# Rescheduling of the hidden-quantisation steps (magnitude, sum, round, clip) on the Scalar and Vector engines, with one plan table per block kind and an unrolled block loop on the Vector engine

A Trainium2 kernel in raw Bass, reviewed for correctness before it was run.

## The reference

~~~python
import numpy as np
import jax
import jax.numpy as jnp
def _softmax(x, axis=-1):
    return jax.nn.softmax(x, axis=axis)
def _gelu(x):
    return jax.nn.gelu(x, approximate=True)
def _silu(x):
    return jax.nn.silu(x)
def _sigmoid(x):
    return jax.nn.sigmoid(x)
def _layernorm(x, axis=-1, eps=1e-05):
    m = jnp.mean(x, axis=axis, keepdims=True)
    v = jnp.var(x, axis=axis, keepdims=True)
    return (x - m) / jnp.sqrt(v + eps)
def _scatter_add(tgt, idx, src, axis=0):
    return tgt.at[idx].add(src)
def _segment_sum(src, seg, n):
    return jax.ops.segment_sum(src, seg, n)
kernel_name = 'mk_adaln_ffn_d1_seqx_r8_2f0212'
def setup_inputs(seed: int=0):
    np.random.seed(seed)
    _w = jnp.asarray
    def _rec_inputs():
        import jax
        import jax.numpy as jnp
        _rk = jax.random.key(seed)
        x = -0.0003929 + 0.9999 * jax.random.normal(jax.random.fold_in(_rk, 1), (128, 32, 512), jnp.float32)
        _lenS = 32 - jax.random.randint(jax.random.fold_in(_rk, 7), (128,), 0, max(1, 32 // 4) + 1, jnp.int32)
        _lenS2 = 32 - jax.random.randint(jax.random.fold_in(_rk, 8), (128,), 0, max(1, 32 // 4) + 1, jnp.int32)
        itok_B_78_3631 = jax.random.randint(jax.random.fold_in(_rk, 11), (128,), 78, 454, jnp.int32)
        return (x, itok_B_78_3631)
    x, itok_B_78_3631 = _rec_inputs()
    def _L0_cond_setup():
        import math
        import jax, jax.numpy as jnp
        import numpy as np
        B, H, N, L = (16, 32, 64, 512)
        DT_MIN, DT_MAX = (0.001, 0.1)
        def _get_kernel(log_dt, C, log_A_real, A_imag, length):
            dt = jnp.exp(log_dt)
            Cc = C[..., 0] + 1j * C[..., 1]
            A = -jnp.exp(log_A_real) + 1j * A_imag
            dtA = A * dt[:, None]
            Ct = Cc * (jnp.exp(dtA) - 1.0) / A
            P = dtA[:, :, None] * jnp.arange(length, dtype=jnp.float32)
            K = 2.0 * jnp.einsum('hn,hnl->hl', Ct, jnp.exp(P)).real
            return K
        key = jax.random.key(seed)
        ks = jax.random.split(key, 5)
        u = jax.random.normal(ks[0], (B, H, L), dtype=jnp.float32)
        log_dt = jax.random.uniform(ks[1], (H,), dtype=jnp.float32) * (math.log(DT_MAX) - math.log(DT_MIN)) + math.log(DT_MIN)
        C = jax.random.normal(ks[2], (H, N, 2), dtype=jnp.float32)
        log_A_real = jnp.log(0.5 * jnp.ones((H, N), dtype=jnp.float32))
        A_imag = math.pi * jnp.broadcast_to(jnp.arange(N, dtype=jnp.float32), (H, N))
        D = jax.random.normal(ks[3], (H,), dtype=jnp.float32)
        length = jax.random.randint(ks[4], (B,), 1, L + 1, dtype=jnp.int32)
        return {'u': u, 'log_dt': log_dt, 'C': C, 'log_A_real': log_A_real, 'A_imag': A_imag, 'D': D, 'length': length}
    _L0_cond_all = _L0_cond_setup()
    _L0_cond_in = {k: v for k, v in _L0_cond_all.items() if k in ('log_dt', 'C', 'log_A_real', 'A_imag', 'D')}
    del _L0_cond_all
    def _L0_ffn_setup():
        import jax, jax.numpy as jnp
        import numpy as np
        _FP8_MAX = 448.0
        def _quantize_fp8(w):
            scale = jnp.maximum(jnp.max(jnp.abs(w)).astype(jnp.float32) / _FP8_MAX, 1e-12)
            w_q = (w / scale).astype(jnp.float8_e4m3fn).astype(jnp.float32)
            return (w_q, scale)
        def _fake_quant_fp8_linear(x, w_q, in_scale, w_scale):
            x_q = jnp.clip(x / in_scale, -_FP8_MAX, _FP8_MAX)
            x_dq = x_q.astype(jnp.float8_e4m3fn).astype(jnp.float32) * in_scale
            w_dq = w_q * w_scale
            return jnp.einsum('bsh,ih->bsi', x_dq, w_dq)
        key = jax.random.key(seed)
        k_x, k_g, k_u, k_d = jax.random.split(key, 4)
        B, S, H, I = (4, 256, 512, 1376)
        x = jax.random.normal(k_x, (B, S, H), dtype=jnp.float32)
        gate = jax.random.normal(k_g, (I, H), dtype=jnp.float32) * 0.05
        up = jax.random.normal(k_u, (I, H), dtype=jnp.float32) * 0.05
        down = jax.random.normal(k_d, (H, I), dtype=jnp.float32) * 0.05
        gate_w, gate_w_scale = _quantize_fp8(gate)
        up_w, up_w_scale = _quantize_fp8(up)
        down_w, down_w_scale = _quantize_fp8(down)
        one = jnp.float32(1.0)
        return {'x': x, 'gate_w': gate_w, 'up_w': up_w, 'down_w': down_w, 'gate_w_scale': gate_w_scale, 'up_w_scale': up_w_scale, 'down_w_scale': down_w_scale, 'gate_in_scale': one, 'up_in_scale': one, 'down_in_scale': one}
    _L0_ffn_all = _L0_ffn_setup()
    _L0_ffn_in = {k: v for k, v in _L0_ffn_all.items() if k in ('gate_w', 'up_w', 'down_w', 'gate_w_scale', 'up_w_scale', 'down_w_scale', 'gate_in_scale', 'up_in_scale', 'down_in_scale')}
    del _L0_ffn_all
    return {'x': x, 'itok_B_78_3631': itok_B_78_3631, 'L0_cond_log_dt': _L0_cond_in['log_dt'], 'L0_cond_C': _L0_cond_in['C'], 'L0_cond_log_A_real': _L0_cond_in['log_A_real'], 'L0_cond_A_imag': _L0_cond_in['A_imag'], 'L0_cond_D': _L0_cond_in['D'], 'L0_ffn_gate_w': _L0_ffn_in['gate_w'], 'L0_ffn_up_w': _L0_ffn_in['up_w'], 'L0_ffn_down_w': _L0_ffn_in['down_w'], 'L0_ffn_gate_w_scale': _L0_ffn_in['gate_w_scale'], 'L0_ffn_up_w_scale': _L0_ffn_in['up_w_scale'], 'L0_ffn_down_w_scale': _L0_ffn_in['down_w_scale'], 'L0_ffn_gate_in_scale': _L0_ffn_in['gate_in_scale'], 'L0_ffn_up_in_scale': _L0_ffn_in['up_in_scale'], 'L0_ffn_down_in_scale': _L0_ffn_in['down_in_scale']}
def reference(x, itok_B_78_3631, L0_cond_log_dt, L0_cond_C, L0_cond_log_A_real, L0_cond_A_imag, L0_cond_D, L0_ffn_gate_w, L0_ffn_up_w, L0_ffn_down_w, L0_ffn_gate_w_scale, L0_ffn_up_w_scale, L0_ffn_down_w_scale, L0_ffn_gate_in_scale, L0_ffn_up_in_scale, L0_ffn_down_in_scale):
    import jax
    import jax.numpy as jnp
    def _L0_cond_ref(u, log_dt, C, log_A_real, A_imag, D, length):
        import math
        import jax, jax.numpy as jnp
        import numpy as np
        B, H, N, L = (16, 32, 64, 512)
        DT_MIN, DT_MAX = (0.001, 0.1)
        def _get_kernel(log_dt, C, log_A_real, A_imag, length):
            dt = jnp.exp(log_dt)
            Cc = C[..., 0] + 1j * C[..., 1]
            A = -jnp.exp(log_A_real) + 1j * A_imag
            dtA = A * dt[:, None]
            Ct = Cc * (jnp.exp(dtA) - 1.0) / A
            P = dtA[:, :, None] * jnp.arange(length, dtype=jnp.float32)
            K = 2.0 * jnp.einsum('hn,hnl->hl', Ct, jnp.exp(P)).real
            return K
        Bq, Hq, Lq = u.shape
        K = _get_kernel(log_dt, C, log_A_real, A_imag, Lq)
        n = 2 * Lq
        kf = jnp.fft.rfft(K, n=n)
        uf = jnp.fft.rfft(u, n=n)
        y = jnp.fft.irfft(uf * kf[None], n=n)[..., :Lq]
        y = y + u * D[:, None]
        mask = (jnp.arange(Lq)[None, :] < length[:, None]).astype(u.dtype)
        return y * mask[:, None, :]
    def _L0_ffn_ref(x, gate_w, up_w, down_w, gate_w_scale, up_w_scale, down_w_scale, gate_in_scale, up_in_scale, down_in_scale):
        import jax, jax.numpy as jnp
        import numpy as np
        _FP8_MAX = 448.0
        def _quantize_fp8(w):
            scale = jnp.maximum(jnp.max(jnp.abs(w)).astype(jnp.float32) / _FP8_MAX, 1e-12)
            w_q = (w / scale).astype(jnp.float8_e4m3fn).astype(jnp.float32)
            return (w_q, scale)
        def _fake_quant_fp8_linear(x, w_q, in_scale, w_scale):
            x_q = jnp.clip(x / in_scale, -_FP8_MAX, _FP8_MAX)
            x_dq = x_q.astype(jnp.float8_e4m3fn).astype(jnp.float32) * in_scale
            w_dq = w_q * w_scale
            return jnp.einsum('bsh,ih->bsi', x_dq, w_dq)
        gate_out = _fake_quant_fp8_linear(x, gate_w, gate_in_scale, gate_w_scale)
        up_out = _fake_quant_fp8_linear(x, up_w, up_in_scale, up_w_scale)
        hidden = jax.nn.silu(gate_out) * up_out
        return _fake_quant_fp8_linear(hidden, down_w, down_in_scale, down_w_scale)
    x = x + _L0_ffn_ref(_L0_cond_ref(x, L0_cond_log_dt, L0_cond_C, L0_cond_log_A_real, L0_cond_A_imag, L0_cond_D, itok_B_78_3631), L0_ffn_gate_w, L0_ffn_up_w, L0_ffn_down_w, L0_ffn_gate_w_scale, L0_ffn_up_w_scale, L0_ffn_down_w_scale, L0_ffn_gate_in_scale, L0_ffn_up_in_scale, L0_ffn_down_in_scale)
    return x
_drawn_inputs = setup_inputs
def setup_inputs(seed=0):
    import zlib
    import numpy as np
    out = dict(_drawn_inputs(seed))
    spreads = {'L0_cond_log_A_real': (-0.6931471824645996, 0.2)}
    factors = {}
    for name, (base, spread) in spreads.items():
        noise = np.random.default_rng([zlib.crc32(name.encode()), seed]).standard_normal(out[name].shape)
        drawn = base * np.exp(spread * noise) if base else spread * noise
        out[name] = jnp.asarray(drawn.astype(out[name].dtype))
    for name, factor in factors.items():
        out[name] = (out[name] * factor).astype(out[name].dtype)
    return out
~~~

## The kernel before

This version passed the check below.

Parts that the change does not touch are left out, as marked.

~~~python
from contextlib import ExitStack
import math
import numpy as np
import concourse.bass as bass
from concourse import mybir
F32 = mybir.dt.float32
F32R = mybir.dt.float32r
BF16 = mybir.dt.bfloat16
I32 = mybir.dt.int32
ALU = mybir.AluOpType
ACT = mybir.ActivationFunctionType
P = 128
B, C, L = 128, 32, 512
N = 64
I = 1376
HB = 4
NBLK = C // HB
TOK = HB * B
LB = L // P
CH = -(-I // P)
TAIL = I - (CH - 1) * P
PAIRS = (CH + 1) // 2
KA, KB = 16, 32
ANGLE, DECAY, SIN, SIN_HALF = 13, 14, 3, 7
M = KB + KA
JC = C // 2
FIRST = 2
LATE = JC - FIRST
LEN0, UNIT, STEPS = M + 1, M + 1 + 4, M + 1 + 4 + KA
CONSTS = STEPS + M
PADK = P - 1
ROW = 640
K_GROUPS = [slice(0, FIRST), slice(FIRST, 6), slice(6, JC)]
WARM = (3, 14)
EARLY, MIDDLE = 2 * P, 5 * P
READ = 1
EMPTY = 2
UP20 = 2.0 ** 20
DOWN20 = 2.0 ** -20
FLOOR = 1.5 * 2.0 ** -6
TOP = 448.0 * 2.0 ** -20
MAGIC = 1.5 * 2.0 ** 23
# ... lines 43 to 46 left out
TURN = 6.283185
PI2_1 = 6.28125
PI2_2 = 2 * math.pi - PI2_1
PI_IN = 3.1415925
def width(c):
    return P if c < CH - 1 else TAIL
def pair_rows(e):
    return (P, 2) if e < PAIRS - 1 else (TAIL, 1)
def adaln_ffn_kernel(nc, xT, xn, params, scales, unit, stepped, wg_d, wu_d, wd_d, out):
    kpad = nc.dram_tensor("kpad_scratch", (C, ROW), F32, kind="Internal")
    toep_d = bass.AP(kpad, 0, [[HB * ROW, NBLK], [1, P], [ROW, HB], [1, L]])
    with ExitStack() as ctx:
        def sb(name, shape, dt=F32):
            return ctx.enter_context(nc.sbuf_tensor(name, shape, dt))
        def sem(name):
            return ctx.enter_context(nc.semaphore(name))
        def bank(name):
            return ctx.enter_context(nc.psum_tensor(name, [P, 512], F32))
# ... lines 65 to 69 left out
        wu = sb("wu", [P, LB, I], BF16)
        wd = sb("wd", [P, CH, L], BF16)
        prm = sb("prm", [P, 6 * JC + CONSTS])
        sl = sb("sl", [P, 6 + B])
# ... lines 74 to 78 left out
        R_GATE, R_UP, S_GATE, S_UP, S_DOWN, R_DOWN, T_UP, D_GATE, D_UP = range(9)
# ... lines 80 to 92 left out
        ht = [sb(f"ht{i}", [P, 2, TOK]) for i in range(2)]
        hq = [sb(f"hq{i}", [P, CH, TOK], BF16) for i in range(2)]
        def inside(tile, lo, *shape):
            flat = tile[:].rearrange("p a b -> p (a b)")
            flat = flat if flat.dtype == F32 else flat.bitcast(F32)
            flat = flat[:, lo:lo + math.prod(shape)]
            if len(shape) == 3:
# ... lines 100 to 135 left out
        def at_least(eng, s, v):
            if not (isinstance(v, int) and v <= 0):
                eng.wait_ge(s, v)
        def k_in_bank(i, half):
# ... lines 140 to 148 left out
        def last_bank(t, cols):
            return gate_ps[0] if cols.start else (y_ps[0], y_ps[1], down_ps[0], down_ps[1])[t]
        block = ctx.enter_context(nc.Block())
        @block.sync
        def _(sp):
# ... lines 154 to 192 left out
            copy_x(1, 1)
            with sp.Fori(0, (NBLK - 4) // 2) as j:
                for par in range(2):
                    at_least(sp, added[par], 16 * (j + 1))
# ... lines 197 to 207 left out
        def _(pool):
# ... lines 209 to 218 left out
            pool.wait_ge(toep_first[2 * HB - 1], 16)
            pool.dma_start(wd[:, 0:CH - 1, :],
                           wd_d[0:(CH - 1) * P, :].rearrange("(k p) n -> p k n", p=P)).then_inc(down_in, 16)
            pool.dma_start(wd[0:TAIL, CH - 1, :], wd_d[(CH - 1) * P:I, :]).then_inc(down_in, 16)
            def add_to_x(g, par, half):
                at_least(pool, out_done, EMPTY + HB * (g + 1))
                at_least(pool, copied[par], 16 * (half + 1))
                pool.dma_start(out[:, bass.ts(g, HB), :], res[par][:], accum_op=ALU.add).then_inc(added[par], 16)
            add_to_x(0, 0, 0)
            with pool.Fori(0, (NBLK - 4) // 2) as j:
                add_to_x(2 * j + 1, 1, j)
                add_to_x(2 * j + 2, 0, j + 1)
# ... lines 231 to 235 left out
        def _(act):
# ... lines 237 to 250 left out
                nc.scalar.activation(whole[:, js], turns[:, js], ACT.Abs).then_inc(abs_turns_ready, 1)
                nc.scalar.activation(wave[:, js, 1], turns[:, js], ACT.Sin, scale=-TURN)
                act.wait_ge(abs_turns_ready, i + 1)
                nc.scalar.activation(wave[:, js, 0], whole[:, js], ACT.Sin, bias=cst[:, M:M + 1],
                                     scale=-TURN).then_inc(wave_ready, 1)
            def copy_k(i):
                for half in range(2):
                    act.wait_ge(k_ready, 2 * i + half + 1)
                    nc.scalar.copy(rows_of_k(i, half), k_in_bank(i, half)).then_inc(k_copied, 1)
            waves(0)
            for part in range(2):
                act.wait_ge(dec_arg_ready, part + 1)
                nc.scalar.activation(dec[:, late_half(part)], arg_in_bank(part), ACT.Exp).then_inc(dec_ready, 1)
            act.wait_ge(fac_ready, 1)
            nc.scalar.activation(sil[0][:, 0:1], fac[:, 0:1], ACT.Silu)
            copy_k(0)
            waves(1)
            waves(2)
            copy_k(1)
            def scale_y(g, h):
                m = HB * g + h
                q = h % 2
                at_least(act, ym_done, m + 1)
                at_least(act, yt_done, m - 1)
                nc.scalar.activation(yv[q][:, 0, :], ym[q][:], ACT.Copy, scale=fac[:, D_GATE:D_GATE + 1])
                nc.scalar.activation(yv[q][:, 1, :], ym[q][:], ACT.Copy, scale=fac[:, D_UP:D_UP + 1])
            def magnitude_y(g, h):
                m = HB * g + h
                q = h % 2
                at_least(act, yr_done, m - 1)
                gate = nc.scalar.activation(yc[q][:, 0, :], ym[q][:], ACT.Abs, scale=fac[:, R_GATE:R_GATE + 1])
                if isinstance(m, int) and m == 0:
                    gate.then_inc(yc_first, 1)
                nc.scalar.activation(yc[q][:, 1, :], ym[q][:], ACT.Abs,
                                     scale=fac[:, R_UP:R_UP + 1]).then_inc(yscaled, 1)
            def abs_prod(m, e, n):
                w, k = pair_rows(e)
                at_least(act, prod_done, n)
                at_least(act, hr_done, m - 1)
                nc.scalar.activation(hc[e % 2][0:w, 0:k], hv[e % 2][0:w, 0:k], ACT.Abs, scale=UP20).then_inc(abs_ready, 1)
            def down_scaled(g, par, half, t):
                if t == 0:
                    at_least(act, copied[par], 16 * (half + 1))
                at_least(act, down_ready, READ + HB * g + t + 1)
                nc.scalar.activation(res[par][:, t, :], down_ps[t % 2][:], ACT.Copy,
                                     scale=fac[:, S_DOWN:S_DOWN + 1]).then_inc(out_done, 1)
            def slots(g, par, half, first, ahead):
                for c in range(CH):
                    n = CH * g + c
                    b = (par + c) % 2
                    w = width(c)
                    at_least(act, gate_ready, n + 1)
                    at_least(act, prod_done, n - 1)
                    nc.scalar.activation(sil[b][0:w, :], gate_ps[b][0:w, :], ACT.Silu,
                                         scale=fac[0:w, S_GATE:S_GATE + 1]).then_inc(silu_done, 1)
                    if c in OUT_SLOTS[:-1] and not first:
                        down_scaled(g - 1, 1 - par, half, OUT_SLOTS.index(c))
                    if c and c % 2 == 0:
                        abs_prod(PAIRS * g + c // 2 - 1, c // 2 - 1, n)
                    if ahead and c in MAGNITUDE_PLAN and not (first and MAGNITUDE_PLAN[c][1] == 0):
                        magnitude_y(g + 1, MAGNITUDE_PLAN[c][1])
                    if ahead and c in SCALE_PLAN and not (first and SCALE_PLAN[c][1] == 0):
                        scale_y(g + 1, SCALE_PLAN[c][1])
                    if c == 0 and not first:
                        abs_prod(PAIRS * g - 1, PAIRS - 1, n)
                    if c == OUT_SLOTS[-1] and not first:
                        down_scaled(g - 1, 1 - par, half, HB - 1)
            act.wait_ge(scales_ready, 1)
            for h in range(HB):
                if h:
                    scale_y(0, h)
                else:
                    act.wait_ge(ym_done, 1)
                magnitude_y(0, h)
            copy_k(2)
            scale_y(1, 0)
            magnitude_y(1, 0)
            slots(0, 0, None, True, 2)
            with act.Fori(0, (NBLK - 4) // 2) as j:
                slots(2 * j + 1, 1, j, False, 2)
                slots(2 * j + 2, 0, j, False, 2)
            slots(NBLK - 3, 1, NBLK // 2 - 2, False, 2)
            slots(NBLK - 2, 0, NBLK // 2 - 2, False, 1)
            slots(NBLK - 1, 1, NBLK // 2 - 1, False, 0)
            abs_prod(PAIRS * NBLK - 1, PAIRS - 1, CH * NBLK)
        @block.tensor
        def _(pe):
            pe.wait_ge(params_in, 16)
            def k_of(i):
                js = K_GROUPS[i]
                pe.wait_ge(g_ready, i + 1)
                for j in range(js.start, js.stop):
                    for t in range(2):
                        for half, rows in enumerate(halves):
                            nc.tensor.matmul(k_in_bank(i, half)[:, j - js.start], gk[rows, j, t],
                                             wave[rows, j, t, 0:KB], start=(j == js.start and t == 0), stop=False)
                for half in range(2):
                    row = slice(N * half, N * half + 1)
                    nc.tensor.matmul(k_in_bank(i, half)[:, :, 0], cst[row, UNIT:UNIT + KA], dsk[row, js],
                                     start=False, stop=True).then_inc(k_ready, 1)
            def warm(count):
                for n in range(count):
                    nc.tensor.matmul(y_ps[n % 2][:], wg[:, 0, 0:P], wg[:, 0:2, 0:EARLY], start=True, stop=True)
            pe.wait_ge(unit_in, 32)
            pe.wait_ge(decay_ready, 1)
            nc.tensor.matmul(y_ps[0][0:LATE, 0:P], sm[:, DECAY, FIRST:], one_by_one[:, 0], start=True,
                             stop=True).then_inc(turned_ready, 1)
            pe.wait_ge(turned_copied, 1)
            for part in range(2):
                js = slice(part * LATE // 2, (part + 1) * LATE // 2)
                nc.tensor.matmul(arg_in_bank(part), decay_t[:, 0], by_step[:, js], start=True,
                                 stop=True).then_inc(dec_arg_ready, 1)
            for n in range(WARM[0]):
                nc.tensor.matmul(y_ps[n % 2][:, 0:6 * JC + CONSTS], prm[:, 0:P], prm[:], start=True, stop=True)
            k_of(0)
            pe.wait_ge(gate_in, 16)
            warm(WARM[1])
            k_of(1)
            def conv(g, par, half, h, distances):
                m = HB * g + h
                if distances[0] == 0:
                    if isinstance(m, int) and m < 2 * HB:
                        pe.wait_ge(toep_first[m], 16)
                    elif h == 0:
                        at_least(pe, conv_in[par], 16 * half)
                    if h == 0:
                        at_least(pe, xt_in[par], 16 * (half + 1))
                    at_least(pe, ym_done, m - 1)
                for d in distances:
                    last = nc.tensor.matmul(y_ps[h % 2][:, d * P:L], toep[par][:, h, d * P:(d + 1) * P],
                                            xt[par][:, h, 0:L - d * P], start=(d == 0), stop=(d == 2))
                if d == 2:
                    last.then_inc(y_ready, 1)
            def down_part(g, par, c):
                for t, k in DOWN_ORDER[HB * c:HB * (c + 1)]:
                    w = width(k)
                    if t == 0:
                        at_least(pe, hq_ready, PAIRS * g + k // 2 + 1)
                    if k == 0:
                        at_least(pe, out_done, EMPTY + HB * g + t - 1)
                    mm = nc.tensor.matmul(down_ps[t % 2][:], hq[par][0:w, k, t * P:(t + 1) * P],
                                          wd[0:w, k, :], start=(k == 0), stop=(k == CH - 1))
                    if k == CH - 1:
                        mm.then_inc(down_ready, 1)
            def by_channel(h):
                pe.wait_ge(yq_ready, h + 1)
                cols = slice(h * B, (h + 1) * B)
                for c in range(2):
                    for ps, wt, version, ready in ((gate_ps, wg, 0, gate_ready), (up_ps, wu, 1, up_ready)):
# ... lines 400 to 402 left out
                        if h == HB - 1:
                            mm.then_inc(ready, 1)
            def beside(g, par, half, c, down, ahead):
                for step, h, distances in CONV_PLAN.get(c, ()):
                    if step <= ahead and (down or (step, h) != (1, 1)):
                        conv(g + step, (par + step) % 2, half + (1 if step == 2 else par), h, distances)
                if down:
                    down_part(g - 1, 1 - par, c)
            def slots(g, par, half, down, ahead):
                for c in range(CH):
                    n = CH * g + c
                    b = (par + c) % 2
                    w = width(c)
                    if not (isinstance(n, int) and n < 2):
                        if c * P == MIDDLE and not down:
                            pe.wait_ge(weights_in, 32)
                        at_least(pe, silu_done, n - 1)
                        at_least(pe, prod_done, n - 1)
                        for lo, hi in (((0, HB - 1), (HB - 1, HB)) if c == 0 else ((0, HB),)):
                            if c == 0 and hi == HB:
                                beside(g, par, half, c, down, ahead)
                            if c == 0:
                                at_least(pe, yq_ready, HB * g + hi)
                            cols = slice(lo * B, hi * B)
                            for ps, wt, version, ready in ((gate_ps, wg, 0, gate_ready), (up_ps, wu, 1, up_ready)):
# ... lines 428 to 430 left out
                                if hi == HB:
                                    mm.then_inc(ready, 1)
                    if c or not down:
                        beside(g, par, half, c, down, ahead)
            for h in range(HB):
                conv(0, 0, 0, h, [0, 1, 3, 2])
# ... lines 437 to 445 left out
            pe.wait_ge(middle_in, 32)
            slots(0, 0, 0, False, 2)
            pe.wait_ge(k_copied, 2 * len(K_GROUPS))
            pe.wait_ge(down_in, 32)
            with pe.Fori(0, (NBLK - 4) // 2) as j:
                slots(2 * j + 1, 1, j, True, 2)
                slots(2 * j + 2, 0, j + 1, True, 2)
            slots(NBLK - 3, 1, (NBLK - 3) // 2, True, 2)
            slots(NBLK - 2, 0, (NBLK - 2) // 2, True, 1)
            slots(NBLK - 1, 1, None, True, 0)
            full = slice(0, L)
            for t, chunks, cols in ((0, range(6), full), (1, range(6), full), (0, range(6, 8), full), (1, range(6, 8), full),
                                    (2, range(6), full), (0, range(8, CH), full), (1, range(8, CH), full),
                                    (2, range(6, CH), full), (3, range(CH), slice(0, L // 2)),
                                    (3, range(CH), slice(L // 2, L))):
                for k in chunks:
                    w = width(k)
                    if t == 0:
                        pe.wait_ge(hq_ready, PAIRS * (NBLK - 1) + k // 2 + 1)
                    if t >= 2 and k == 0:
                        pe.wait_ge(out_done, EMPTY + HB * (NBLK - 1) + t - 3)
                    mm = nc.tensor.matmul(last_bank(t, cols)[:, cols], hq[1][0:w, k, t * P:(t + 1) * P],
                                          wd[0:w, k, cols], start=(k == 0), stop=(k == CH - 1))
                    if k == CH - 1:
                        mm.then_inc(down_ready, 1)
        @block.vector
        def _(dve):
# ... lines 473 to 478 left out
            def after(tag):
                dve.wait_ge(chain, tag)
            def link(ins):
                after(did(ins))
# ... lines 483 to 488 left out
            v.memset(fac[:], 0.0).then_inc(out_done, EMPTY)
            dve.wait_ge(params_in, 16)
            pr = prm[:, 0:5 * JC].rearrange("p (f h) -> p f h", f=5)
            ai, cc = pr[:, 2:3, :], pr[:, 3:5, :]
# ... lines 493 to 507 left out
            after(e)
            e = did(v.tensor_scalar(ek, ek, MAGIC, None, ALU.subtract))
            after(e)
            e = did(v.scalar_tensor_tensor(er, ek, -LN2_HI, ex, ALU.mult, ALU.add))
# ... lines 512 to 514 left out
            after(e)
            e = did(v.tensor_scalar(eq, er, 1.0 / math.factorial(7), None, ALU.mult))
            dve.wait_ge(scales_in, 16)
            v.reciprocal(f(R_GATE), sc(0))
            after(e)
# ... lines 520 to 535 left out
            v.tensor_tensor(f(S_UP), f(T_UP), f(R_DOWN), ALU.mult)
            v.tensor_scalar(f(D_GATE), f(R_GATE), DOWN20, None, ALU.mult)
            after(e)
            e = did(v.scalar_tensor_tensor(s(8, 2), eq, 1.0, two_k, ALU.add, ALU.mult))
            v.tensor_scalar(f(D_UP), f(R_UP), DOWN20, None, ALU.mult).then_inc(fac_ready, 1)
            after(e)
            v.scalar_tensor_tensor(decay, ar, -1.0, dt, ALU.mult, ALU.mult).then_inc(decay_ready, 1)
            a = did(v.tensor_tensor(s(15), ai, dt, ALU.mult))
            v.tensor_tensor(s(16), ai, dt, ALU.mult)
            after(a)
            a = did(v.tensor_scalar(s(17), s(15), float(KB), None, ALU.mult))
            dve.wait_ge(decay_ready, 1)
            b = did(v.tensor_scalar(x, decay, -87.0, None, ALU.max))
            def in_steps(ap):
                return ap.rearrange("p j (t m) -> p j t m", m=KA)
# ... lines 551 to 559 left out
            after(a)
            a = did(v.tensor_scalar(kt, kt, MAGIC, None, ALU.subtract))
            after(b)
            b = did(v.tensor_scalar(kx, kx, MAGIC, None, ALU.subtract))
            after(a)
            a = did(v.scalar_tensor_tensor(r, kt, -PI2_1, thetas, ALU.mult, ALU.add))
# ... lines 566 to 575 left out
            after(b)
            b = did(v.tensor_scalar(qx, rx, 1.0 / math.factorial(7), None, ALU.mult))
            after(a)
            a = did(v.tensor_scalar(whole[:, js], turns[:, js], MAGIC, MAGIC, ALU.add, ALU.subtract))
# ... lines 580 to 599 left out
            b = did(v.tensor_tensor(qx, qx, two_x, ALU.mult))
            v.tensor_scalar(less, two_x, -1.0, None, ALU.add)
            v.tensor_tensor(gre, s(30), s(31), ALU.subtract)
            c = did(v.tensor_tensor(gim, s(29), s(32), ALU.add))
            after(c)
            b = did(v.tensor_tensor(expm1, qx, less, ALU.add))
            dve.wait_ge(sines_ready, 1)
            a = did(v.scalar_tensor_tensor(sr, s(SIN_HALF), -2.0, s(SIN_HALF), ALU.mult, ALU.mult))
            after(b)
            b = did(v.tensor_scalar(expx, expm1, 1.0, None, ALU.add))
            c = did(v.tensor_tensor(g, g, both(norm), ALU.mult))
            after(b)
# ... lines 612 to 625 left out
            def g_of(i):
                js = K_GROUPS[i]
                n = js.stop - js.start
                dve.wait_ge(wave_ready, i + 1)
                dve.wait_ge(dec_ready, FIRST if i == 0 else FIRST + 2)
                after(a)
                w = did(v.tensor_tensor(wave[:, js], wave[:, js],
# ... lines 633 to 642 left out
            w = did(v.tensor_tensor(in_steps(turns[:, js]), tau_by_j(js), steps(js), ALU.mult))
            last = did(v.tensor_copy(lenf[:], leni))
            after(w)
            w = did(v.tensor_scalar(whole[:, js], turns[:, js], MAGIC, MAGIC, ALU.add, ALU.subtract))
            after(last)
            v.tensor_scalar(mask[:, 0, :], lenf[:], cst[:, LEN0:LEN0 + 1], None, ALU.is_gt)
            after(w)
            v.tensor_tensor(turns[:, js], turns[:, js], whole[:, js], ALU.subtract).then_inc(turns_ready, 1)
            js = K_GROUPS[2]
            w = did(v.tensor_tensor(in_steps(turns[:, js]), tau_by_j(js), steps(js), ALU.mult))
            v.tensor_scalar(mask[:, 1, :], lenf[:], cst[:, LEN0 + 1:LEN0 + 2], None, ALU.is_gt)
            after(w)
            w = did(v.tensor_scalar(whole[:, js], turns[:, js], MAGIC, MAGIC, ALU.add, ALU.subtract))
            v.tensor_scalar(mask[:, 2, :], lenf[:], cst[:, LEN0 + 2:LEN0 + 3], None, ALU.is_gt)
            after(w)
            v.tensor_tensor(turns[:, js], turns[:, js], whole[:, js], ALU.subtract).then_inc(turns_ready, 1)
            v.tensor_scalar(mask[:, 3, :], lenf[:], cst[:, LEN0 + 3:LEN0 + 4], None, ALU.is_gt).then_inc(scales_ready, 1)
            g_of(1)
            g_of(2)
            dve.wait_ge(scales_ready, 1)
            def mask_y(g, h):
                m = HB * g + h
                q = h % 2
                at_least(dve, y_ready, m + 1)
                at_least(dve, yscaled, m - 1)
                v.tensor_tensor(ym[q][:], y_ps[q][:], mask[:].rearrange("p k b -> p (k b)"),
                                ALU.mult).then_inc(ym_done, 1)
            def sum_y(g, h):
                m = HB * g + h
                q = h % 2
                at_least(dve, yscaled, m + 1)
                v.scalar_tensor_tensor(yt[q][:], yc[q][:], FLOOR, yv[q][:], ALU.max, ALU.add).then_inc(yt_done, 1)
            def yq_of(par, h):
                return yq[par][:, :, :, h * B:(h + 1) * B].rearrange("p v k b -> p (v k) b")
            def round_y(g, par, h):
                m = HB * g + h
                q = h % 2
                at_least(dve, yt_done, m + 1)
                at_least(dve, up_ready, CH * (g - 1))
                v.scalar_tensor_tensor(yq_of(par, h), yc[q][:].rearrange("p v (k b) -> p (v k) b", k=LB), FLOOR,
                                       yt[q][:].rearrange("p v (k b) -> p (v k) b", k=LB), ALU.max, ALU.subtract,
                                       reverse1=True).then_inc(yr_done, 1)
            def clip_y(g, par, h):
                at_least(dve, yr_done, HB * g + h + 1)
                v.tensor_scalar(yq_of(par, h), yq_of(par, h), TOP, -TOP, ALU.min, ALU.max).then_inc(yq_ready, 1)
            def product(n, m, par, c):
                b, w = (par + c) % 2, width(c)
                at_least(dve, silu_done, n + 1)
                at_least(dve, up_ready, n + 1)
                if c % 2 == 0:
                    at_least(dve, t_done, m - 1)
                v.scalar_tensor_tensor(hv[c // 2 % 2][0:w, c % 2], up_ps[b][0:w, :], fac[0:w, S_UP:S_UP + 1],
                                       sil[b][0:w, :], ALU.mult, ALU.mult).then_inc(prod_done, 1)
            def rounded_sum(m, e):
                w, k = pair_rows(e)
                at_least(dve, abs_ready, m + 1)
                at_least(dve, hr_done, m - 1)
                v.scalar_tensor_tensor(ht[e % 2][0:w, 0:k], hc[e % 2][0:w, 0:k], FLOOR, hv[e % 2][0:w, 0:k],
                                       ALU.max, ALU.add).then_inc(t_done, 1)
            def rounded(m, g, par, e):
                w, k = pair_rows(e)
                at_least(dve, t_done, m + 1)
                if e == 0:
                    at_least(dve, down_ready, READ + HB * (g - 1))
                v.scalar_tensor_tensor(hq[par][0:w, 2 * e:2 * e + k, :], hc[e % 2][0:w, 0:k], FLOOR,
                                       ht[e % 2][0:w, 0:k], ALU.max, ALU.subtract, reverse1=True).then_inc(hr_done, 1)
            def clip(m, par, e):
                w, k = pair_rows(e)
                at_least(dve, hr_done, m + 1)
                part = hq[par][0:w, 2 * e:2 * e + k, :]
                v.tensor_scalar(part, part, TOP, -TOP, ALU.min, ALU.max).then_inc(hq_ready, 1)
            def residual(t, ps, part, cols):
                if t == 0:
                    dve.wait_ge(xlast_in, 16)
                dve.wait_ge(down_ready, READ + HB * (NBLK - 1) + t + part + 1)
                v.scalar_tensor_tensor(xt[0][:, t, cols], ps[:, cols], f(S_DOWN), xt[0][:, t, cols],
                                       ALU.mult, ALU.add).then_inc(last_done, 1)
            def left_over(g, par, c, late):
                last = PAIRS * g - 1
                if c == 0:
                    if late:
                        rounded(last - 2, g - 1, 1 - par, PAIRS - 3)
                    rounded(last - 1, g - 1, 1 - par, PAIRS - 2)
                if c == 1:
                    rounded_sum(last, PAIRS - 1)
                    if late:
                        clip(last - 2, 1 - par, PAIRS - 3)
                    clip(last - 1, 1 - par, PAIRS - 2)
                    rounded(last, g - 1, 1 - par, PAIRS - 1)
                    clip(last, 1 - par, PAIRS - 1)
            def slots(g, par, ahead, late, behind):
                first = isinstance(g, int) and g == 0
                h_plan, y_plan = (H_LATE, ROUND_LATE) if behind else (H_PLAN, ROUND_PLAN)
                for c in range(CH):
                    n = CH * g + c
                    m = PAIRS * g + c // 2
                    e = c // 2 - 1
                    if first and c == 3:
                        rounded(m - 1, g, par, 0)
                    product(n, m, par, c)
                    if c == CH - 1 and behind:
                        clip(m - 3, par, PAIRS - 4)
                    if c % 2 == 0 and c and not (c == CH - 1 and behind):
                        rounded_sum(m - 1, e)
                    if first and c == 1:
                        round_y(1, 1, 0)
                        clip_y(1, 1, 0)
                    elif ahead and c in MASK_PLAN:
                        mask_y(g + 1, MASK_PLAN[c])
                    if c < 2 and not first:
                        left_over(g, par, c, late)
                    if c in h_plan and c < 9 and not (first and c == 3):
                        rounded(PAIRS * g + h_plan[c], g, par, h_plan[c])
                    if ahead and c in SUM_PLAN and not (first and c == 2):
                        sum_y(g + 1, SUM_PLAN[c])
                    if c - 1 in h_plan and c < CH - 1:
                        clip(PAIRS * g + h_plan[c - 1], par, h_plan[c - 1])
                    if ahead and c in y_plan and not (first and c == 3):
                        round_y(g + 1, 1 - par, y_plan[c])
                        clip_y(g + 1, 1 - par, y_plan[c])
                    if c == 9:
                        rounded(PAIRS * g + h_plan[c], g, par, h_plan[c])
                    if ahead == 2 and c == (10 if behind else 9):
                        mask_y(g + 2, 0)
                    if c == CH - 1 and behind:
                        rounded_sum(m - 1, e)
                    elif c == CH - 1:
                        clip(m - 2, par, PAIRS - 3)
            def sum_half(part):
                dve.wait_ge(yscaled if part else yc_first, 1)
                last = v.scalar_tensor_tensor(yt[0][:, part], yc[0][:, part], FLOOR, yv[0][:, part], ALU.max, ALU.add)
                if part:
                    last.then_inc(yt_done, 1)
            mask_y(0, 0)
            dve.wait_ge(ym_done, 1)
            v.tensor_scalar(yv[0][:, 0, :], ym[0][:], f(D_GATE), None, ALU.mult)
            link(v.tensor_scalar(yv[0][:, 1, :], ym[0][:], f(D_UP), None, ALU.mult))
            sum_half(0)
            mask_y(0, 1)
            sum_half(1)
            round_y(0, 0, 0)
            mask_y(0, 2)
            clip_y(0, 0, 0)
            sum_y(0, 1)
            round_y(0, 0, 1)
            mask_y(0, 3)
            clip_y(0, 0, 1)
            sum_y(0, 2)
            round_y(0, 0, 2)
            clip_y(0, 0, 2)
            mask_y(1, 0)
            sum_y(0, 3)
            round_y(0, 0, 3)
            clip_y(0, 0, 3)
            sum_y(1, 0)
            dve.wait_ge(k_ready, 2 * len(K_GROUPS))
            slots(0, 0, 2, False, True)
            for stored_k in k_stored:
                dve.wait_ge(stored_k, 16)
            slots(1, 1, 2, True, False)
            with dve.Fori(0, (NBLK - 4) // 2) as j:
                slots(2 * j + 2, 0, 2, False, False)
                slots(2 * j + 3, 1, 2, False, False)
            slots(NBLK - 2, 0, 1, False, True)
            slots(NBLK - 1, 1, 0, True, False)
            last = PAIRS * NBLK - 1
            rounded(last - 1, NBLK - 1, 1, PAIRS - 2)
            rounded_sum(last, PAIRS - 1)
            clip(last - 1, 1, PAIRS - 2)
            rounded(last, NBLK - 1, 1, PAIRS - 1)
            clip(last, 1, PAIRS - 1)
            for t, part, cols in LAST_PARTS:
                residual(t, last_bank(t, cols), part, cols)
CONV_PLAN = {
    7: [(2, 0, [0])], 8: [(2, 0, [1, 3])], 9: [(2, 0, [2]), (2, 1, [0])], 10: [(2, 1, [1, 3])],
    0: [(1, 1, [2])], 1: [(1, 2, [0])], 2: [(1, 2, [1, 3])], 3: [(1, 2, [2]), (1, 3, [0])],
    4: [(1, 3, [1, 3])], 5: [(1, 3, [2])],
}
MASK_PLAN = {0: 1, 3: 2, 5: 3}
SCALE_PLAN = {0: (1, 0), 1: (1, 1), 4: (1, 2), 6: (1, 3)}
MAGNITUDE_PLAN = {1: (1, 0), 2: (1, 1), 5: (1, 2), 7: (1, 3)}
SUM_PLAN = {2: 0, 3: 1, 6: 2, 8: 3}
ROUND_PLAN = {3: 0, 4: 1, 7: 2, 9: 3}
ROUND_LATE = {3: 0, 5: 1, 7: 2, 9: 3}
H_PLAN = {3: 0, 5: 1, 7: 2, 9: 3}
H_LATE = {3: 0, 7: 1, 9: 2}
OUT_SLOTS = [5, 7, 9, 10]
DOWN_ORDER = [(t, k) for tiles, chunks in (((0, 1), range(6)), ((0, 1), range(6, CH)), ((2, 3), range(CH)))
              for t in tiles for k in chunks]
LAST_PARTS = [(0, 0, slice(0, L)), (1, 0, slice(0, L)), (2, 0, slice(0, L)),
              (HB - 1, 0, slice(0, L // 2)), (HB - 1, 1, slice(L // 2, L))]
def trig_constants():
    t = np.zeros((P, CONSTS), np.float32)
    t[:, 0:KB] = np.arange(KB)
    t[:, KB:M] = KB * np.arange(KA)
    t[:, M] = math.pi / 2
    t[:, LEN0:UNIT] = np.arange(P)[:, None] + P * np.arange(LB)[None, :]
    t[:, STEPS:] = np.concatenate([np.arange(KB), np.arange(KA)]) / (2 * math.pi)
    t[0, UNIT] = t[N, UNIT] = 1.0
    return t
def kernel(**inputs):
    import concourse.bacc as bacc
    from concourse.bass_utils import run_bass_kernel_spmd
    a = {k: np.asarray(v) for k, v in inputs.items()}
    x = a["x"]
    xt = x.transpose(1, 2, 0).reshape(NBLK, HB, LB, P, B)[:, :, :, ::-1, :]
    xt = xt.transpose(0, 3, 1, 2, 4).reshape(NBLK, P, HB, L)
    def by_channel(z):
        return z.reshape(JC, 2, N).transpose(1, 2, 0).reshape(P, JC)
    log_dt = np.broadcast_to(a["L0_cond_log_dt"][:, None], (C, N))
    params = np.concatenate([by_channel(z) for z in (
        log_dt, a["L0_cond_log_A_real"], a["L0_cond_A_imag"], a["L0_cond_C"][..., 0], a["L0_cond_C"][..., 1],
        np.broadcast_to(a["L0_cond_D"][:, None], (C, N)))] + [trig_constants()], axis=1)
    scales = np.stack([a[f"L0_ffn_{n}"].reshape(()) for n in
                       ("gate_in_scale", "up_in_scale", "down_in_scale", "gate_w_scale", "up_w_scale", "down_w_scale")])
    lengths = a["itok_B_78_3631"].astype(np.int32).view(np.float32)
    scales = np.broadcast_to(np.concatenate([scales.astype(np.float32), lengths])[None, :], (P, 6 + B))
    unit = np.eye(P, dtype=np.float32)
    stepped = np.kron(np.eye(LATE, dtype=np.float32), trig_constants()[0:1, 0:M]).reshape(LATE, LATE, M)
    def by_k(w):
        return w.T.reshape(LB, P, I).transpose(1, 0, 2)
    arrays = {
        "in_xT": xt, "in_x": x, "in_params": params, "in_scales": scales, "in_unit": unit, "in_stepped": stepped,
        "in_gate": by_k(a["L0_ffn_gate_w"]), "in_up": by_k(a["L0_ffn_up_w"]), "in_down": a["L0_ffn_down_w"].T,
    }
    nc = bacc.Bacc("TRN2", target_bir_lowering=False, num_devices=1)
    arrays = {k: np.ascontiguousarray(z) for k, z in arrays.items()}
    args = [nc.dram_tensor(k, z.shape, mybir.dt.from_np(z.dtype), kind="ExternalInput").ap() for k, z in arrays.items()]
    args.append(nc.dram_tensor("out", (B, C, L), F32, kind="ExternalOutput").ap())
    adaln_ffn_kernel(nc, *args)
    r = run_bass_kernel_spmd(nc, [arrays], core_ids=[0])
    return r.results[0]["out"]
~~~

## The change

The change moves the hidden layer's rounding work to slots where the Vector engine has room. Each block receives a plan that says in which slot each pair is rounded, and the plan of the block before tells `left_over` what is still owed. The last pair's magnitude on the Scalar engine moves from slot 0 to slot 1 of the next block, and the mask for two blocks ahead moves to slot 10. The Vector engine's block loop is unrolled so that each block can use its own plan.

~~~diff
--- before.py
+++ after.py
@@ -304,16 +304,16 @@
                     nc.scalar.activation(sil[b][0:w, :], gate_ps[b][0:w, :], ACT.Silu,
                                          scale=fac[0:w, S_GATE:S_GATE + 1]).then_inc(silu_done, 1)
                     if c in OUT_SLOTS[:-1] and not first:
                         down_scaled(g - 1, 1 - par, half, OUT_SLOTS.index(c))
+                    if c == 1 and not first:
+                        abs_prod(PAIRS * g - 1, PAIRS - 1, n - 1)
                     if c and c % 2 == 0:
                         abs_prod(PAIRS * g + c // 2 - 1, c // 2 - 1, n)
                     if ahead and c in MAGNITUDE_PLAN and not (first and MAGNITUDE_PLAN[c][1] == 0):
                         magnitude_y(g + 1, MAGNITUDE_PLAN[c][1])
                     if ahead and c in SCALE_PLAN and not (first and SCALE_PLAN[c][1] == 0):
                         scale_y(g + 1, SCALE_PLAN[c][1])
-                    if c == 0 and not first:
-                        abs_prod(PAIRS * g - 1, PAIRS - 1, n)
                     if c == OUT_SLOTS[-1] and not first:
                         down_scaled(g - 1, 1 - par, half, HB - 1)
             act.wait_ge(scales_ready, 1)
             for h in range(HB):
@@ -716,59 +716,55 @@
                     dve.wait_ge(xlast_in, 16)
                 dve.wait_ge(down_ready, READ + HB * (NBLK - 1) + t + part + 1)
                 v.scalar_tensor_tensor(xt[0][:, t, cols], ps[:, cols], f(S_DOWN), xt[0][:, t, cols],
                                        ALU.mult, ALU.add).then_inc(last_done, 1)
-            def left_over(g, par, c, late):
+            def left_over(g, par, c, before):
                 last = PAIRS * g - 1
                 if c == 0:
-                    if late:
+                    if PAIRS - 3 not in before.values():
                         rounded(last - 2, g - 1, 1 - par, PAIRS - 3)
                     rounded(last - 1, g - 1, 1 - par, PAIRS - 2)
                 if c == 1:
-                    rounded_sum(last, PAIRS - 1)
-                    if late:
+                    if 9 not in before or before[9] != PAIRS - 3:
                         clip(last - 2, 1 - par, PAIRS - 3)
                     clip(last - 1, 1 - par, PAIRS - 2)
+                    rounded_sum(last, PAIRS - 1)
                     rounded(last, g - 1, 1 - par, PAIRS - 1)
                     clip(last, 1 - par, PAIRS - 1)
-            def slots(g, par, ahead, late, behind):
-                first = isinstance(g, int) and g == 0
-                h_plan, y_plan = (H_LATE, ROUND_LATE) if behind else (H_PLAN, ROUND_PLAN)
+            def slots(g, par, ahead, before, plan):
+                first = before is None
                 for c in range(CH):
                     n = CH * g + c
                     m = PAIRS * g + c // 2
-                    e = c // 2 - 1
                     if first and c == 3:
                         rounded(m - 1, g, par, 0)
                     product(n, m, par, c)
-                    if c == CH - 1 and behind:
-                        clip(m - 3, par, PAIRS - 4)
-                    if c % 2 == 0 and c and not (c == CH - 1 and behind):
-                        rounded_sum(m - 1, e)
+                    if c == CH - 1 and c in plan:
+                        rounded(PAIRS * g + plan[c], g, par, plan[c])
+                    if c % 2 == 0 and 0 < c < CH - 1:
+                        rounded_sum(m - 1, c // 2 - 1)
                     if first and c == 1:
                         round_y(1, 1, 0)
                         clip_y(1, 1, 0)
                     elif ahead and c in MASK_PLAN:
                         mask_y(g + 1, MASK_PLAN[c])
                     if c < 2 and not first:
-                        left_over(g, par, c, late)
-                    if c in h_plan and c < 9 and not (first and c == 3):
-                        rounded(PAIRS * g + h_plan[c], g, par, h_plan[c])
+                        left_over(g, par, c, before)
+                    if c in plan and c < 9 and not (first and c == 3):
+                        rounded(PAIRS * g + plan[c], g, par, plan[c])
                     if ahead and c in SUM_PLAN and not (first and c == 2):
                         sum_y(g + 1, SUM_PLAN[c])
-                    if c - 1 in h_plan and c < CH - 1:
-                        clip(PAIRS * g + h_plan[c - 1], par, h_plan[c - 1])
-                    if ahead and c in y_plan and not (first and c == 3):
-                        round_y(g + 1, 1 - par, y_plan[c])
-                        clip_y(g + 1, 1 - par, y_plan[c])
-                    if c == 9:
-                        rounded(PAIRS * g + h_plan[c], g, par, h_plan[c])
-                    if ahead == 2 and c == (10 if behind else 9):
-                        mask_y(g + 2, 0)
-                    if c == CH - 1 and behind:
-                        rounded_sum(m - 1, e)
-                    elif c == CH - 1:
-                        clip(m - 2, par, PAIRS - 3)
+                    if c - 1 in plan:
+                        clip(PAIRS * g + plan[c - 1], par, plan[c - 1])
+                    if ahead and c in ROUND_PLAN and not (first and c == 4):
+                        round_y(g + 1, 1 - par, ROUND_PLAN[c])
+                        clip_y(g + 1, 1 - par, ROUND_PLAN[c])
+                    if c == 9 and c in plan:
+                        rounded(PAIRS * g + plan[c], g, par, plan[c])
+                    if c == CH - 1:
+                        if ahead == 2:
+                            mask_y(g + 2, 0)
+                        rounded_sum(m - 1, PAIRS - 2)
             def sum_half(part):
                 dve.wait_ge(yscaled if part else yc_first, 1)
                 last = v.scalar_tensor_tensor(yt[0][:, part], yc[0][:, part], FLOOR, yv[0][:, part], ALU.max, ALU.add)
                 if part:
@@ -795,17 +791,17 @@
             round_y(0, 0, 3)
             clip_y(0, 0, 3)
             sum_y(1, 0)
             dve.wait_ge(k_ready, 2 * len(K_GROUPS))
-            slots(0, 0, 2, False, True)
+            slots(0, 0, 2, None, H_BEHIND)
             for stored_k in k_stored:
                 dve.wait_ge(stored_k, 16)
-            slots(1, 1, 2, True, False)
-            with dve.Fori(0, (NBLK - 4) // 2) as j:
-                slots(2 * j + 2, 0, 2, False, False)
-                slots(2 * j + 3, 1, 2, False, False)
-            slots(NBLK - 2, 0, 1, False, True)
-            slots(NBLK - 1, 1, 0, True, False)
+            slots(1, 1, 2, H_BEHIND, H_BEHIND)
+            slots(2, 0, 2, H_BEHIND, H_EVEN)
+            for g in range(3, NBLK - 2):
+                slots(g, g % 2, 2, H_EVEN, H_EVEN)
+            slots(NBLK - 2, 0, 1, H_EVEN, H_BEHIND)
+            slots(NBLK - 1, 1, 0, H_BEHIND, H_LAST)
             last = PAIRS * NBLK - 1
             rounded(last - 1, NBLK - 1, 1, PAIRS - 2)
             rounded_sum(last, PAIRS - 1)
             clip(last - 1, 1, PAIRS - 2)
@@ -821,12 +817,12 @@
 MASK_PLAN = {0: 1, 3: 2, 5: 3}
 SCALE_PLAN = {0: (1, 0), 1: (1, 1), 4: (1, 2), 6: (1, 3)}
 MAGNITUDE_PLAN = {1: (1, 0), 2: (1, 1), 5: (1, 2), 7: (1, 3)}
 SUM_PLAN = {2: 0, 3: 1, 6: 2, 8: 3}
-ROUND_PLAN = {3: 0, 4: 1, 7: 2, 9: 3}
-ROUND_LATE = {3: 0, 5: 1, 7: 2, 9: 3}
-H_PLAN = {3: 0, 5: 1, 7: 2, 9: 3}
-H_LATE = {3: 0, 7: 1, 9: 2}
+ROUND_PLAN = {4: 0, 5: 1, 7: 2, 9: 3}
+H_BEHIND = {3: 0, 7: 1, 10: 2}
+H_EVEN = {3: 0, 7: 1, 9: 2, 10: 3}
+H_LAST = {3: 0, 5: 1, 7: 2, 9: 3}
 OUT_SLOTS = [5, 7, 9, 10]
 DOWN_ORDER = [(t, k) for tiles, chunks in (((0, 1), range(6)), ((0, 1), range(6, CH)), ((2, 3), range(CH)))
               for t in tiles for k in chunks]
 LAST_PARTS = [(0, 0, slice(0, L)), (1, 0, slice(0, L)), (2, 0, slice(0, L)),
~~~

## The check

The check is the build for the chip, then a run in the instruction-level simulator with its race detector on. The run must end, and the outputs must be finite and agree with the reference within bounds. The ways it can end:

A. it passes
B. a data race: two accesses to the same memory (SBUF, PSUM or DRAM) that nothing orders, a PSUM bank conflict among them
C. a semaphore race: a wait that different increments can meet, or an increment or clear that is not ordered with a wait and can change what the wait sees
D. deadlock or hang: instructions wait on each other for ever, whether the build finds the cycle, the simulator stops, or the run times out
E. NaN or inf turns up in an output or on the way
F. wrong values: finite, but they differ from the reference by more than the check allows
G. a read of memory that was never written or still holds another tile's data, or an access out of bounds
H. the build refuses the kernel: no space, an operand or instruction that the hardware rules do not allow, or a check of the builder such as low-precision accumulation
I. the chip stops the program with an error

## The review, before the run

Sizes: `CH` is 11, `PAIRS` is 6, `NBLK` is 8, and slots run c = 0..10. Each pair must pass once, in order, through `product`, `abs_prod`, `rounded_sum`, `rounded` and `clip`. Only `clip` increments `hq_ready`, and PE counts six per block: `at_least(pe, hq_ready, PAIRS * g + k // 2 + 1)`.

**hq_ready, the riskiest count.** In-block clips come from `if c - 1 in plan`, with c at most 10. A plan entry at slot 10 would need c = 11, so its clip must come from the next block's `left_over`.
- `H_EVEN = {3: 0, 7: 1, 9: 2, 10: 3}`: pairs 0, 1 and 2 are clipped at c = 4, 8 and 10. `left_over` clips pairs 3 (`before[9]` is 2), 4 and 5. That is six.
- `H_LAST`: pairs 0 to 3 are clipped at c = 4, 6, 8 and 10, and the tail clips pairs 4 and 5. That is six.
- `H_BEHIND = {3: 0, 7: 1, 10: 2}`: pairs 0 and 1 are clipped at c = 4 and 8. Pair 2 is rounded at c = 10. `left_over` then clips `last - 2`, `last - 1` and `last`, which are pairs 3, 4 and 5. Nothing clips pair 2, so the block gives five.

The old code had `clip(m - 3, par, PAIRS - 4)` at slot 10 for this case; it was removed without a replacement. Blocks 0, 1 and 6 use `H_BEHIND`, so `hq_ready` can reach at most 45. The last block waits for 48.

**Where it stops.**
- Block 0 leaves `hq_ready` at 5 once `left_over` has run in block 1, slot 1.
- PE, working on block 0's down product during block 1, needs 6 for chunk 10 at slot 4. DVE supplies it with block 1's pair 0 clip at c = 4. PE has already issued slot 4's gate and up matmuls, so this one gets through.
- Block 1's pair 1 clip at c = 8 brings the count to 7.
- At block 2, slot 0, PE calls `beside` before the second group of gate/up matmuls (`if c == 0 and hi == HB`). `down_part(1, ..)` takes chunks 0 to 3. Chunk 2 needs 6 + 1 + 1 = 8.
- The eighth increment is the clip of block 1's pair 3, in DVE's `left_over` at block 2, c = 1. It stands behind `product(22, ..)`, which waits for `up_ready` ≥ 23. ACT's silu likewise waits for `gate_ready` ≥ 23.
- Both increments sit on the `hi == HB` matmuls, after PE's blocked wait. PE waits for DVE and DVE for PE, so the run cannot end.

**Does something else fail earlier?**
- PE reads of `hq` in block 0: from pair 2 on, each wait is met by a clip later than needed. Pair 2 is read after `hq_ready` ≥ 3, and DVE had already waited for its rounding (`hr_done` ≥ 3 in `rounded_sum(4, ..)`). The read is unclipped but ordered, so it is no race.
- `hq[0]` reuse in block 2: `rounded` with e = 0 waits for `down_ready` ≥ READ + 4. Safe.
- `hc`: the moved `abs_prod(PAIRS * g - 1, PAIRS - 1, n - 1)` waits for `prod_done` ≥ 11g and `hr_done` ≥ 6g - 2. Rounding of pair 3 is done by c = 0 of the new block. Safe.
- `hv`: `product` of pair m waits for `t_done` ≥ m - 1; pair 5's sum at c = 1 precedes the product at c = 2. Safe.
- Slot 10: silu precedes `abs_prod(4, ..)`, which needs `hr_done` ≥ 3. DVE rounds pair 2 right after the product and before the sum. No cycle there.
- `ym`, `yc`, `yt`: `mask_y(g + 2, 0)` at c = 10 needs `y_ready`, produced by PE at c = 9. ACT's `scale_y` at the next c = 0 waits for `ym_done`. `ROUND_PLAN` at c = 4 follows `SUM_PLAN` at c = 2. Safe.
- Unrolling the DVE loop: g runs 3 to 5 with parity `g % 2`, and the counts agree with the other engines' `Fori` trips. Safe.
- Numerics: pair 2 would miss saturation at 448, which matters only if the run ended.

The least trusted place is `left_over` with `before = H_BEHIND`, where no clip of `last - 3` exists.

A 2%, B 2%, C 1%, D 91%, E 0.5%, F 2%, G 0.5%, H 0.5%, I 0.5%

Forecast: D

## The result

The version deadlocked.

~~~text
DeadlockException: Deadlock detected!
simulate(): machine quiescent with 9 timeline(s) still parked — deadlock:
  core 0 I-1569: parked on DeviceAcquire { device: Engine { engine: PE, component: WAIT_STAGE }, role: OTHER, parts: DeviceParts { mask: 65535, mode: 0 } }
  core 0 I-1569: parked on SemWait { wait: SyncWait { sync_type: semaphore, id: 153, ant_name: Some("hq_ready"), wait_mode: sem_ge_reg, wait_value: None, wait_reg: Some("PE_tmp_1566") }, receive_overhead_ns: 29 }
  core 0 I-1571: parked on DeviceAcquire { device: Engine { engine: PE, component: WAIT_STAGE }, role: OTHER, parts: DeviceParts { mask: 65535, mode: 0 } }
  core 0 I-1573: parked on DeviceAcquire { device: Engine { engine: PE, component: WAIT_STAGE }, role: OTHER, parts: DeviceParts { mask: 65535, mode: 0 } }
  core 0 I-2865: parked on SemWait { wait: SyncWait { sync_type: semaphore, id: 148, ant_name: Some("silu_done"), wait_mode: sem_ge_imm, wait_value: Some(23), wait_reg: None }, receive_overhead_ns: 11 }
  core 0 I-3597: parked on SemWait { wait: SyncWait { sync_type: semaphore, id: 114, ant_name: Some("added1"), wait_mode: sem_ge_reg, wait_value: None, wait_reg: Some("SP_tmp_93") }, receive_overhead_ns: 0 }
  core 0 I-3601: parked on SemWait { wait: SyncWait { sync_type: semaphore, id: 162, ant_name: Some("out_done"), wait_mode: sem_ge_reg, wait_value: None, wait_reg: Some("Pool_tmp_191") }, receive_overhead_ns: 8 }
  core 0 I-545: parked on SemWait { wait: SyncWait { sync_type: semaphore, id: 146, ant_name: Some("gate_ready"), wait_mode: sem_ge_reg, wait_value: None, wait_reg: Some("Activation_tmp_541") }, receive_overhead_ns: 4 }
  Core 0: ACT waits for PE, PE waits for DVE, DVE waits for ACT.
  The program has branches, so an instruction said to be still to come may never run.
  Core 0: ACT is stuck at I-545 (RegisterAlu, just before kernel.py:304): gate_ready (Sem146) is 22 and must be >= 23. PE I-1307 (Matmult, kernel.py:429) adds 1 on each pass of its loop, and PE is stuck in that loop at I-1569; 54 more instructions would add to it.
  Core 0: PE is stuck at I-1569 (Matmult, kernel.py:391): hq_ready (Sem153) is 7 and must be >= 8. DVE I-2878 (TensorScalarPtr, kernel.py:713) would add 1, but comes 8 instructions after I-2865, where DVE is stuck; 37 more instructions would add to it.
  Core 0: DVE is stuck at I-2865 (EventSemaphore, just before kernel.py:694): silu_done (Sem148) is 22 and must be >= 23. ACT I-393 (Activation, kernel.py:304) adds 1 on each pass of its loop, and ACT is stuck in that loop at I-545; 54 more instructions would add to it.
[cut]
~~~

## The repair

A later version passed the same check. Against the failing version:

~~~diff
--- before.py
+++ after.py
@@ -718,20 +718,19 @@
                 v.scalar_tensor_tensor(xt[0][:, t, cols], ps[:, cols], f(S_DOWN), xt[0][:, t, cols],
                                        ALU.mult, ALU.add).then_inc(last_done, 1)
             def left_over(g, par, c, before):
                 last = PAIRS * g - 1
                 if c == 0:
                     if PAIRS - 3 not in before.values():
                         rounded(last - 2, g - 1, 1 - par, PAIRS - 3)
                     rounded(last - 1, g - 1, 1 - par, PAIRS - 2)
                 if c == 1:
-                    if 9 not in before or before[9] != PAIRS - 3:
-                        clip(last - 2, 1 - par, PAIRS - 3)
+                    clip(last - 2, 1 - par, PAIRS - 3)
                     clip(last - 1, 1 - par, PAIRS - 2)
                     rounded_sum(last, PAIRS - 1)
                     rounded(last, g - 1, 1 - par, PAIRS - 1)
                     clip(last, 1 - par, PAIRS - 1)
             def slots(g, par, ahead, before, plan):
                 first = before is None
                 for c in range(CH):
                     n = CH * g + c
                     m = PAIRS * g + c // 2
@@ -757,18 +756,20 @@
                         clip(PAIRS * g + plan[c - 1], par, plan[c - 1])
                     if ahead and c in ROUND_PLAN and not (first and c == 4):
                         round_y(g + 1, 1 - par, ROUND_PLAN[c])
                         clip_y(g + 1, 1 - par, ROUND_PLAN[c])
                     if c == 9 and c in plan:
                         rounded(PAIRS * g + plan[c], g, par, plan[c])
                     if c == CH - 1:
                         if ahead == 2:
                             mask_y(g + 2, 0)
+                        if PAIRS - 3 not in plan.values():
+                            clip(PAIRS * g + PAIRS - 4, par, PAIRS - 4)
                         rounded_sum(m - 1, PAIRS - 2)
             def sum_half(part):
                 dve.wait_ge(yscaled if part else yc_first, 1)
                 last = v.scalar_tensor_tensor(yt[0][:, part], yc[0][:, part], FLOOR, yv[0][:, part], ALU.max, ALU.add)
                 if part:
                     last.then_inc(yt_done, 1)
             mask_y(0, 0)
             dve.wait_ge(ym_done, 1)
             v.tensor_scalar(yv[0][:, 0, :], ym[0][:], f(D_GATE), None, ALU.mult)
~~~

## Which parts matter

Each of these was run through the same check:

- only the part of the repair at lines 727 to 728 (from `if 9 not in before or before[9] != PAIRS - 3:`) of the failing version: deadlocked, as before
- only the part of the repair at lines 766 to 766 (from `rounded_sum(m - 1, PAIRS - 2)`) of the failing version: passed the check

## Why

**The fault.** The change removed the Vector engine's only clip of pair 2 for blocks that run plan `H_BEHIND`. The old slot 10 had `clip(m - 3, par, PAIRS - 4)`. In the new code, in-block clips come only from `if c - 1 in plan`. `H_BEHIND = {3: 0, 7: 1, 10: 2}` rounds pair 2 at slot 10, so its clip would need a slot 11, which does not exist. The next block's `left_over` clips `last - 2`, `last - 1` and `last`, which are pairs 3, 4 and 5. Pair 2 is rounded and never clipped.

Only `clip` increments `hq_ready`. PE expects six increments per block: `at_least(pe, hq_ready, PAIRS * g + k // 2 + 1)`. An `H_BEHIND` block gives five.

**The arithmetic.**
- Block 0 clips pairs 0 and 1 in its own slots, which gives 2. `left_over` in block 1 adds three, which gives 5.
- Block 1 clips pair 0 at slot 4 and pair 1 at slot 8, which gives 7. This is the tool's value.
- In block 2, slot 0, `down_part(1, ..)` takes chunks 0 to 3. Chunks 0 and 1 need 7. Chunk 2 needs 6 + 1 + 1 = 8. This is the value PE lacks.

**The cycle, in code order.**
- PE, slot 0 of block 2: the first matmul group, then `beside`, then the second group, whose `if hi == HB:` carries `mm.then_inc(ready, 1)`. The `hq_ready` wait is inside `beside`, so PE holds back the increment of `gate_ready` that stands after it.
- ACT: `at_least(act, gate_ready, n + 1)` with n = 22 needs 23 and sees 22. The silu that increments `silu_done` stands after it.
- DVE: `product` at n = 22 first waits for `silu_done` ≥ 23 and sees 22. The next clip in its code is in `left_over` at slot 1, after that wait. It would be the eighth increment.

So PE waits for DVE, DVE for ACT and ACT for PE, as the tool states. The parked `added1` and `out_done` waits of SP and Pool are not on this cycle.

Block 0 ran short too but got past. Its chunk 10 needs 6 at slot 4 of block 1. PE issues that slot's gate and up matmuls before `beside`, so DVE can reach block 1's first clip and lend its increment.

**The repair.** These lines before the last `rounded_sum` cure it:

`if PAIRS - 3 not in plan.values():`
`clip(PAIRS * g + PAIRS - 4, par, PAIRS - 4)`

Only `H_BEHIND` lacks pair 3, so only its blocks get the added clip. They again give six increments, and pair 2 is again limited to `TOP`. The clip's own wait, `hr_done`, is met by `rounded` earlier in the same slot. When DVE ends block 1's slots, the count is then 9. This part alone passed the check. It restores missing work as well as the count, so it does more than quiet the checker.

The change in `left_over` has no effect. `before` is only `None`, `H_BEHIND` or `H_EVEN`; the first never reaches `left_over`. `H_BEHIND` has no key 9 and `H_EVEN` maps 9 to 2, so the old condition was always true. That part alone deadlocked as before.

**Not settled.** Whether the outputs would also exceed the bound with the count restored but pair 2 unclipped was not run. The moved magnitude, the new mask slot and the unrolled loop are in the version that passed with the one-part repair, so they are not the cause.

## On a chip

Yes, it would very probably hang there too, though it was not run on a chip. The circular wait is built from the kernel's own semaphore waits and the order of instructions within each engine, and the Trainium skill's page "Debugging Trainium Hangs" lists an unsatisfiable set of semaphore waits as a cause of hangs.

## The review in hindsight

The review was right in letter and cause. The deciding step was to list, for each plan table, which pair is clipped in which slot and what `left_over` still clips: "Nothing clips pair 2, so the block gives five." It then carried the running count to 7 against PE's need for 8 at block 2, slot 0, and both numbers appear in the tool's message. It also showed why block 0 escapes, so the stop was placed in the right block.

One detail differs from the tool's report, though the review's shorter cycle is real too, since `up_ready` is incremented by the same held-back matmul group. The review says the eighth clip "stands behind `product(22, ..)`, which waits for `up_ready` ≥ 23", and closes the cycle as "PE waits for DVE and DVE for PE". The first wait in `product` is `at_least(dve, silu_done, n + 1)`, ahead of the `up_ready` wait. DVE therefore parks on `silu_done`, and the cycle passes through ACT. The review mentions ACT's silu beside it but does not put it in the chain. The order of the two waits in `product` shows this, and the forecast does not depend on it.

## What to carry to other kernels

When a schedule is moved into plan tables, list for every table each item and each of its steps, across the block boundary, and check that each step occurs exactly once. A step defined as "one slot after the entry" loses any entry in the last slot unless other code, in that block or the next, picks it up. Where a semaphore is a running count, a missing increment can be covered for a while by the next block's increments, so carry the count until a wait stands ahead of the very work that would supply it.
